# A change to a kernel

A Trainium2 kernel in Tile. Each change is traced through the code before it is run; then its result is given, and at the end why.

## The inputs

From the reference program:

~~~python
kernel_name = 'mk_cond_resid_d2_seqx_r8_4ef627'
~~~

The reference program's inputs, by name, type and shape:

~~~text
x: float32 [64, 32, 512]
itok_B_0_15: int32 [64]
itok_Bx16_0_63: int32 [64, 16]
itok_B_207_1644: int32 [64]
L0_cond_weights: float32 [16, 32, 32]
L1_cond_Wq: float32 [4096, 512]
L1_cond_Wk: float32 [1024, 512]
L1_cond_Wv: float32 [1024, 512]
L1_cond_Wo: float32 [512, 4096]
L1_cond_q_norm_w: float32 [128]
L1_cond_k_norm_w: float32 [128]
L1_cond_k_cache: float32 [64, 32, 8, 128]
L1_cond_v_cache: float32 [64, 32, 8, 128]
~~~

## The kernel

This version passes the check below. Parts that the changes do not touch are left out, as marked.

~~~python
import math
from collections import defaultdict
from contextlib import ExitStack
import numpy as np
import concourse.bass as bass
import concourse.tile as tile
from concourse import mybir
from concourse.masks import make_identity
from concourse._compat import with_exitstack
F32 = mybir.dt.float32
I32 = mybir.dt.int32
AF = mybir.ActivationFunctionType
ALU = mybir.AluOpType
AX = mybir.AxisListType
PSUM = bass.MemoryType.PSUM
DRAM = bass.MemoryType.DRAM
P = 128
B, S, HID = 64, 32, 512
D, HQ, HK = 128, 32, 8
# ... lines 20 to 22 left out
LK = L + S
NCOND = 16
BT = P // S
NT = B // BT
NHH = 2
GH = HK // NHH
QH = GH * REP
KC = HID // P
# ... lines 31 to 43 left out
SLABS = 1
# ... lines 45 to 48 left out
TRIG = 2
DEN_LOW, DEN_HIGH = 1e-15, 1e15
@with_exitstack
def cond_resid_paged_attention_kernel(
    ctx: ExitStack,
    tc: tile.TileContext,
    x: bass.AP,
    cond: bass.AP,
    lens: bass.AP,
    lens_row: bass.AP,
    pages: bass.AP,
    pages_v: bass.AP,
    w_cond: bass.AP,
    wq: bass.AP,
    wk: bass.AP,
    wv: bass.AP,
    wo: bass.AP,
    qn_w: bass.AP,
    kn_w: bass.AP,
    kt: bass.AP,
    vc: bass.AP,
    inv_freq: bass.AP,
    out: bass.AP,
):
    nc = tc.nc
    HD = D // 2
    const = ctx.enter_context(tc.tile_pool(name="const", bufs=1))
    dram = ctx.enter_context(tc.tile_pool(name="dram", bufs=1, space=DRAM))
    whole = ExitStack()
    whole.enter_context(tc.manual_schedule(engines={mybir.EngineType.SP, mybir.EngineType.PE}))
# ... lines 79 to 82 left out
    freq = const.tile([P, HD], F32, tag="freq", name="freq")
# ... lines 84 to 89 left out
    ident = const.tile([P, P], F32, tag="ident", name="ident")
    make_identity(nc, ident)
    row_i = const.tile([P, 1], I32, tag="row_i", name="row_i")
    nc.vector.tensor_scalar(row_i, part_i, S - 1, None, ALU.bitwise_and)
    row = const.tile([P, 1], F32, tag="row", name="row")
    nc.vector.tensor_copy(row, row_i)
    bds = [const.tile([P, P], F32, tag=f"bd{i}", name=f"bd{i}") for i in range(2)]
    for bd in bds:
# ... lines 98 to 104 left out
    half_pi = const.tile([P, 1], F32, tag="half_pi", name="half_pi")
# ... lines 106 to 108 left out
    def positions():
        nc.vector.memset(half_pi, math.pi / 2)
# ... lines 111 to 113 left out
    def reduced(t0, tmp):
        t1 = t0 + TRIG
        n = TRIG * HD
        ang, turns, red = (tmp[:, i, :] for i in range(3))
        nc.vector.tensor_tensor(
            ang.rearrange("p (t f) -> p t f", f=HD),
            freq.unsqueeze(1).to_broadcast([P, TRIG, HD]),
            pos[:, t0:t1].unsqueeze(2).to_broadcast([P, TRIG, HD]),
            ALU.mult,
        )
        nc.vector.tensor_scalar(turns, ang, 1.0 / TWO_PI, ROUND, ALU.mult, ALU.add)
        nc.vector.tensor_scalar(turns, turns, ROUND, None, ALU.subtract)
        nc.vector.scalar_tensor_tensor(red, turns, -C1, ang, ALU.mult, ALU.add)
        nc.vector.scalar_tensor_tensor(red, turns, -C2, red, ALU.mult, ALU.add)
        nc.vector.scalar_tensor_tensor(red, turns, -C3, red, ALU.mult, ALU.add)
        nc.vector.tensor_scalar(red, red, PI_IN, -PI_IN, ALU.min, ALU.max)
    def sines(trig, tmp):
        _, turns, red = (tmp[:, i, :] for i in range(3))
        nc.scalar.activation(trig[:, 1, :, :].rearrange("p t f -> p (t f)"), red, AF.Sin)
        nc.scalar.activation(turns, red, AF.Abs)
        nc.scalar.activation(
            trig[:, 0, :, :].rearrange("p t f -> p (t f)"),
            turns,
            AF.Sin,
            bias=half_pi,
            scale=-1.0,
        )
# ... lines 141 to 153 left out
    x1t_d = [
        dram.tile([P, KC * P], F32, tag=f"x1t_d{t}", name=f"x1t_d{t}") for t in range(NT)
    ]
    x1_d = [
        dram.tile([S, KC, BT, P], F32, tag=f"x1_d{t}", name=f"x1_d{t}") for t in range(NT)
# ... lines 159 to 169 left out
    def run(exact):
        with ExitStack() as pools:
            steps_of(exact, pools)
    def steps_of(exact, pools):
        def pool(name, bufs, **kw):
            return pools.enter_context(
                tc.tile_pool(name=f"{name}_{int(exact)}", bufs=bufs, **kw)
            )
        wpool = pool("weights", 1)
        kv = pool("kv", 1 if exact else 2)
        act = pool("act", 2)
        work = pool("work", 2)
        small = pool("small", 4)
        if exact:
# ... lines 184 to 191 left out
        uid = f"x{int(exact)}"
# ... lines 193 to 199 left out
        if exact:
# ... lines 201 to 203 left out
        wt = {}
        def load_w(kind, hh, g=0, part=slice(0, 4), eng=nc.sync):
            if kind == "q":
                src = wq[:, (hh * QH + g * REP) * D : (hh * QH + (g + 1) * REP) * D]
            elif kind == "o":
# ... lines 209 to 211 left out
            if part.start == 0:
                wt[kind, hh, g] = wpool.tile(
                    [P, 4, 512], F32, tag=f"w{kind}{g}", name=f"w{kind}{g}_{hh}_{uid}"
                )
            t = wt[kind, hh, g]
            if kind == "o" and not exact:
                src = src.rearrange("(h j p) e -> h p j e", h=REP, p=S)
                for h in range(part.start, part.stop):
                    nc.sync.dma_start(t[h * S : (h + 1) * S, :, :], src[h])
                return
            eng.dma_start(t[:, part, :], src.rearrange("(c p) e -> p c e", p=P)[:, part, :])
        def load_parts(which, hh, at):
            if 0 <= at < 2 * len(which):
                kind, g = which[at // 2]
                load_w(kind, hh, g, slice(at % 2 * 2, at % 2 * 2 + 2))
        outputs = [("o", g) for g in range(GH)]
        def conditions(t, kind):
            _, number = nc.values_load_multi_w_load_instructions(
                cond_row[:, t, :],
                engines=[kind],
                min_val=0,
                max_val=NCOND - 1,
                skip_runtime_bounds_check_because="a batch's condition is one of those there are",
            )
            return number
        def load_cond_weights(t, eng=nc.sync, kind=mybir.EngineType.SP):
            number = conditions(t, kind)
            for i in range(BT):
                blk = slice(i * S, (i + 1) * S)
                eng.dma_start(
                    bds[t % 2][blk, blk],
                    w_cond.rearrange("(n s) e -> n s e", s=S)[bass.ds(number[i], 1)].rearrange(
                        "o s e -> (o s) e"
                    ),
                )
        last_k = []
        def page_numbers(b):
            with ExitStack() as order:
                if exact and last_k:
                    order.enter_context(tc.issue_after(last_k[0]))
                _, page = nc.values_load_multi_w_load_instructions(
                    pages_sb[b : b + 1, :],
                    engines=[mybir.EngineType.SP],
                    min_val=0,
                    max_val=PAGES - 1,
                    skip_runtime_bounds_check_because="a block table names pages of the cache",
# ... lines 258 to 260 left out
        def load_k(hh, b, half):
# ... lines 262 to 264 left out
            k_raw = kv.tile(
                [P, HP, GH, PSIZE], F32, tag="k_t", name=f"k_t_{hh}_{b}_{half}_{uid}", bufs=3
            )
            for j in range(HP):
                nc.sync.dma_start(
                    k_raw[:, j, :, :].rearrange("p g r -> p (g r)"),
                    kt[hh, bass.ds(page[half * HP + j], 1)].rearrange("o d e -> (o d) e"),
                )
            return k_raw
        def load_all(hh, b):
            k_raw = kv.tile([P, NPP, GH, PSIZE], F32, tag="k_all", name=f"k_t_{hh}_{b}_{uid}")
            page = page_numbers(b)
            for j in range(NPP):
                nc.sync.dma_start(
                    k_raw[:, j, :, :].rearrange("p g r -> p (g r)"),
                    kt[hh, bass.ds(page[j], 1)].rearrange("o d e -> (o d) e"),
                )
                r, c = j % BT * PSIZE, j // BT
                ins = nc.sync.dma_start(
                    v_ring[r : r + PSIZE, c, :, 0:D],
                    vc.rearrange("(p r h) (g d) -> p h r g d", r=PSIZE, h=NHH, g=GH)[
                        bass.ds(page[j], 1), hh
# ... lines 287 to 291 left out
        def fetch(n, c, **place):
            place = place or {"tag": "raw", "bufs": RAW}
# ... lines 294 to 296 left out
            raw = work.tile([P, GH, D], F32, name=f"raw_{b}_{c}_{uid}", **place)
            nc.gpsimd.indirect_dma_start(
# ... lines 299 to 301 left out
                in_offset=bass.IndirectOffsetOnAxis(
# ... lines 303 to 306 left out
        def fill_v(b, c, raw):
# ... lines 308 to 310 left out
            if c % 2 == 0:
                both = slice(c, c + 2)
# ... lines 313 to 321 left out
        def x1_a(st):
            if st.pair is None:
                tag = "sums" if st.n and not exact else "acc"
                st.acc = work.tile([P, HID], F32, tag=tag, name=f"acc_{st.name}", bufs=2)
            else:
                i = st.n % 2
                if i == 0:
                    st.pair.read = work.tile(
                        [P, 2, HID], F32, tag="os", name=f"read_{st.name}", bufs=1
                    )
                st.acc = st.pair.read[:, i]
            src = acc_d[st.t] if st.hh else x[st.t * P : (st.t + 1) * P, :]
            nc.sync.dma_start(st.acc, src)
        def x1_t(st):
            if st.hh:
                st.x1t = work.tile([P, KC, P], F32, tag="x1t", name=f"x1t_{st.name}", bufs=1)
                nc.sync.dma_start(st.x1t.rearrange("p c q -> p (c q)"), x1t_d[st.t])
        def x1_c(st):
            if st.hh:
                return
            pm = ps_p.tile([P, KC, P], F32, tag="pp", name=f"pmix_{st.name}")
            bd = bds[st.t % 2]
            if exact:
                flat = pm.rearrange("p c q -> p (c q)")
                nc.tensor.matmul(flat, bd, st.acc, start=True, stop=True)
                nc.vector.tensor_tensor(st.acc, flat, st.acc, ALU.add)
                return
            for c in range(KC):
                nc.tensor.matmul(
                    pm[:, c, :],
                    st.acc[:, c * P : (c + 1) * P],
                    bd,
                    start=c == 0,
                    stop=c == KC - 1,
                    skip_group_check=True,
                )
# ... lines 358 to 368 stand in the diff
                return
            if exact:
                pm = ps_p.tile([P, KC, P], F32, tag="pp", name=f"px1t_{st.name}")
                for c in range(KC):
                    nc.tensor.transpose(pm[:, c, :], st.acc[:, c * P : (c + 1) * P], ident)
                x1_copy(st, pm)
                return
            nc.vector.transpose(
                st.acc.rearrange("p (j d) -> p j d", d=S),
                st.x1t.rearrange("p c (b s) -> p (c b) s", s=S),
            )
        def with_own(t):
            bd = bds[t % 2]
# ... lines 382 to 388 stand in the diff
                    st.acc[k * S : (k + 1) * S].rearrange("s (j d) -> s j d", d=S),
                )
        trigs = {}
        def new_trig(t0):
            trig = spare.get(("trig", t0))
            if trig is None:
                trig = work.tile(
                    [P, 2, TRIG, HD], F32, tag="trig", name=f"trig{t0}_{uid}", bufs=1
                )
            trigs[t0 // TRIG] = trig
            return trigs[t0 // TRIG]
        def rot_tile(st, kind):
            table = work.tile([P, 2, 2, HD], F32, tag="rot", name=f"rot_{kind}_{st.name}", bufs=4)
            st.rot[kind] = table
            return table
        def rot_tables(st, kinds=("q", "k")):
            trig = trigs[st.t // TRIG]
            c, s = trig[:, 0, st.t % TRIG, :], trig[:, 1, st.t % TRIG, :]
            for kind in kinds:
                w, table = norm_w[kind], rot_tile(st, kind)
                w1, w2 = w[:, 0:HD], w[:, HD:D]
                nc.gpsimd.tensor_tensor(table[:, 0, 0, :], w1, c, ALU.mult)
                nc.gpsimd.tensor_tensor(table[:, 0, 1, :], w2, c, ALU.mult)
                nc.vector.scalar_tensor_tensor(
                    table[:, 1, 0, :], w2, -1.0, s, ALU.mult, ALU.mult
                )
                nc.gpsimd.tensor_tensor(table[:, 1, 1, :], w1, s, ALU.mult)
        def keep_rot(st, kind, eng=nc.sync):
            eng.dma_start(rot_d[st.t, kind], st.rot[kind].rearrange("p a e f -> p (a e f)"))
        def load_rot(st, kind):
            nc.sync.dma_start(rot_tile(st, kind).rearrange("p a e f -> p (a e f)"), rot_d[st.t, kind])
        def project(st, w, name):
            pp = ps_p.tile([P, 512], F32, tag="pp", name=name)
            for c in range(KC):
                nc.tensor.matmul(
                    pp, st.x1t[:, c, :], w[:, c, :], start=(c == 0), stop=(c == KC - 1)
                )
            return pp
        def squares(pp, name):
            sq = work.tile([P, 4, D], F32, tag="w2", name=f"sq_{name}", bufs=1)
            ms = small.tile([P, 4], F32, tag="ms", name=f"ms_{name}")
            for h in range(4):
                nc.scalar.activation(
                    sq[:, h, :],
                    pp[:, h * D : (h + 1) * D],
# ... lines 434 to 437 left out
            rs = small.tile([P, 4], F32, tag="rs", name=f"rs_{name}")
            nc.gpsimd.tensor_scalar(ms, ms, EPS, None, ALU.add)
            nc.gpsimd.tensor_tensor(rs, ms, minus_half, ALU.pow)
            return rs
        def norm_rope(st, pp, name, kind, rs, to=None):
            cw, sw = st.rot[kind][:, 0], st.rot[kind][:, 1]
            p4 = pp.rearrange("p (h e f) -> p h e f", h=4, e=2)
            r = work.tile([P, 4, 2, HD], F32, tag="w1", name=f"rope_{name}", bufs=1)
            nc.vector.tensor_tensor(
                r.rearrange("p h e f -> p h (e f)"),
                pp.rearrange("p (h d) -> p h d", h=4),
# ... lines 449 to 451 left out
            u = work.tile([P, 4, 2, HD], F32, tag="w2", name=f"ropeu_{name}", bufs=1)
            for e in range(2):
                nc.vector.tensor_tensor(
                    u[:, :, e, :],
                    p4[:, :, 1 - e, :],
                    sw[:, e, :].unsqueeze(1).to_broadcast([P, 4, HD]),
# ... lines 458 to 461 left out
            def scaled():
                nc.vector.tensor_tensor(
                    rd if to is None else to,
                    rd,
                    rs.unsqueeze(2).to_broadcast([P, 4, D]),
# ... lines 467 to 470 left out
        def transposed(rd, name):
            pt = ps_p.tile([P, 4, P], F32, tag="pp", name=f"pt_{name}")
            for h in range(4):
                nc.tensor.transpose(pt[:, h, :], rd[:, h, :], ident)
            return pt
        def columns(st, bt):
            return q_ring[:, bt if exact else (st.n * BT + bt) % (BT + 1)]
        kept, in_slots = [], []
        def turn_rows(st, i, rd):
            tag = "pn" if norm_at[0] else "slab"
            part = work.tile([P, 4, P], F32, tag=tag, name=f"rows{i}_{st.name}", bufs=1)
# ... lines 482 to 486 left out
        def spread(st, bt):
            src = heads_d[st.n].rearrange("k (b d) i c -> b k d (i c)", b=BT)[bt]
            to = columns(st, bt).rearrange("p i c -> p (i c)")
            for k in range(4):
                eng = nc.gpsimd if st is steps[-1] else nc.sync
                eng.dma_start(to[k * S : (k + 1) * S], src[k])
        def by_tensor(st):
            return st.n < 2 or exact
        EARLY = {0: "z", 1: "u2", 2: "sums", 3: "os"}
        outputs_due, squared = [], []
        def finish(st, i, pp, name, kind):
            outputs_due.append((st, i, pp, name, kind))
            while outputs_due and (st.pair is None or not in_slots):
                square_next()
                norm_next()
                norm_end()
        def square_next():
            if outputs_due and not squared:
                _, _, pp, name, _ = outputs_due[0]
                squared.append(squares(pp, name))
        begun, norm_at = [], [None]
        def norm_next():
            if squared:
                st, i, pp, name, kind = outputs_due.pop(0)
                begun.append(normed(st, i, pp, name, kind, squared.pop()))
# ... lines 512 to 514 left out
        def normed(st, i, pp, name, kind, rs):
            if not by_tensor(st):
                scaled = norm_rope(st, pp, name, kind, rs)
                return lambda: turn_rows(st, i, scaled())
            if exact:
                to = rows[:, :, i, :]
            else:
                tag = EARLY.get(i, "slab")
                to = work.tile(
# ... lines 524 to 527 left out
                    bufs={"slab": SLABS, "sums": 2}.get(tag, 1),
                )
            st.rows[i] = to
            return norm_rope(st, pp, name, kind, rs, to)
        def to_columns(st, i, copy=nc.scalar.copy):
            pt = transposed(st.rows[i], f"{i}_{st.name}")
            p4 = pt.rearrange("p h (b s) -> p b h s", b=BT)
            first = 0 if exact else st.n * BT % (BT + 1)
            n = min(BT, BT + 1 - first)
            to = q_ring[:, :, i, :].rearrange("p b (h s) -> p b h s", h=4)
            copy(to[:, first : first + n], p4[:, 0:n])
            if n < BT:
                copy(to[:, 0 : BT - n], p4[:, n:BT])
        def k_a(st):
            name = f"k_{st.name}"
            finish(st, GH, project(st, wt["k", st.hh, 0], f"pp_{name}"), name, "k")
# ... lines 544 to 547 left out
        def v_product(st):
            return project(st, wt["v", st.hh, 0], f"pp_v_{st.name}")
# ... lines 550 to 552 left out
        def v_copy(st, pp):
            nc.scalar.copy(new_v(st), pp.rearrange("p (g d) -> p g d", g=GH))
        def q_a(st, g):
            name = f"q_{st.name}_{g}"
            finish(st, g, project(st, wt["q", st.hh, g], f"pp_{name}"), name, "q")
        def q_b(st, g):
            to_columns(st, g)
        SETS = [(("q", 0), ("q", 1)), (("q", 2), ("q", 3)), (("k", 0), ("v", 0))]
# ... lines 561 to 568 left out
        def pair_x(pair):
            pair.x = early.rearrange("p (i c q) -> p i c q", i=7, c=2)
            for i, st in enumerate(pair.both):
                st.x1t = pair.x[:, 2 * i : 2 * i + 2].rearrange("p a c q -> p (a c) q")
        def load_x(st):
            nc.sync.dma_start(st.x1t.rearrange("p c q -> p (c q)"), x1t_d[st.t])
        def sums_x(pair, which=(0, 1)):
# ... lines 576 to 582 left out
        def halves(hh, k):
            w0, w1 = (wt[kind, hh, g] for kind, g in SETS[k])
            flat = lambda w, i: w[:, 2 * i : 2 * i + 2, :].rearrange("p c e -> p (c e)")
            return flat(w0, 0), flat(w0, 1), flat(w1, 0), flat(w1, 1)
        def sums_tile(name):
            return work.tile([P, 2 * 512], F32, tag="sums", name=name, bufs=2)
# ... lines 589 to 591 left out
        def products(pair, k):
# ... lines 593 to 607 left out
            def bank(what):
                return ps_p.tile([P, 512], F32, tag="pp", name=f"{what}_{name}")
            def temp(what):
                return work.tile([P, 512], F32, tag=what, name=f"{what}_{name}", bufs=1)
            def add(to, a, b):
                nc.vector.tensor_tensor(to, a, b, ALU.add)
            def done(st, e, src):
                kind, g = e
                finish(st, g if kind == "q" else GH, src, f"{kind}{g}_{st.name}", kind)
# ... lines 617 to 640 left out
            def p5():
                t["c"] = bank("pc")
                product(t["c"], S1, w(T1), True)
                if values_too:
                    add(new_v(s1), p4(t["u3"]), p4(t["c"]))
                else:
                    t["u3"] = temp("u3")
                    add(t["u3"], t["c"], t["z"])
# ... lines 649 to 655 left out
            def p7():
                product(t["b"], S3, t[3])
                if values_too:
                    t["u3"] = temp("u3")
                    add(t["u3"], t["b"], t["z"])
                else:
                    add(t["u3"], t["b"], t["u3"])
                    done(s1, e1, t["u3"])
# ... lines 664 to 671 left out
        def out_proj(st, part, halfway=None):
            if part.start == 0:
                st.po = ps_p.tile([P, HID], F32, tag="pp", name=f"pout_{st.name}")
            for i in range(part.start, part.stop):
                if halfway and i == 3 * QH // 4:
                    halfway()
                nc.tensor.matmul(
                    st.po,
                    st.ot[:, i, :],
                    wt["o", st.hh, i // 4][:, i % 4, :],
# ... lines 682 to 684 left out
            if part.stop == QH:
                nc.vector.tensor_tensor(st.acc, st.po, st.acc, ALU.add)
                if exact or st is steps[-1]:
                    store(st)
        def w_out(hh, what, i, n):
            lo, hi = slice(0, HID // 2), slice(HID // 2, HID)
# ... lines 691 to 694 left out
            return wt["o", hh, i // REP][:, i % REP : i % REP + n, cols]
        def shift_o(hh, g, op=ALU.subtract):
            t = wt["o", hh, g]
            lo, hi = t[:, :, 0 : HID // 2], t[:, :, HID // 2 : HID]
            nc.vector.tensor_tensor(hi, hi, lo, op)
        class Both:
# ... lines 701 to 703 left out
            def bank(self, what):
                return ps_p.tile([P, 2, HID // 2], F32, tag="pp", name=f"{what}_{self.name}")
# ... lines 706 to 720 left out
            def add(self, st, k, a):
                to = st.acc[:, k * (HID // 2) : (k + 1) * (HID // 2)]
                nc.vector.tensor_tensor(to, a, to, ALU.add)
            def first(self, e):
# ... lines 725 to 741 left out
            def sums(self, k):
# ... lines 743 to 745 left out
                if k == 0:
                    self.x1 = work.tile(
                        [P, QH // 2, P], F32, tag="os", name=f"os_{self.name}", bufs=1
                    )
                    nc.vector.tensor_tensor(self.x1, a21, a22, ALU.add)
                elif k == 1:
# ... lines 752 to 769 left out
            def t23(self, j):
                t = work.tile([P, 2, 2, HID // 2], F32, tag="sums", name=f"ts{j}_{self.name}", bufs=2)
# ... lines 772 to 807 left out
            def plan(self, n):
                for slot, e in zip(range(3, 11), range(8)):
                    later_of(n, slot, lambda e=e: self.first(e))
                n += 1
                self.t = {}
                for k in range(3):
                    at(n, 1 + k, lambda k=k: self.sums(k))
                for slot, e in zip((3, 4, 6, 7), range(4)):
                    later_of(n, slot, lambda e=e: self.p53(e))
                at(n, 8, lambda: self.t23(0))
                for j in range(4):
                    if j:
                        later_of(n, 9 + j, lambda j=j: self.p4_of(j - 1))
                    later_of(n, 9 + j, lambda j=j: self.p67(j))
                    later_of(n, 9 + j, lambda j=j: self.t4(j))
                    if j < 3:
                        later_of(n, 9 + j, lambda j=j: self.t23(j + 1))
                later_of(n, 13, lambda: self.p4_of(3), self.last)
        def store(st):
            nc.sync.dma_start(
                out[st.t * P : (st.t + 1) * P, :] if st.hh else acc_d[st.t], st.acc
            )
        def reload(st):
            st.acc = work.tile([P, HID], F32, tag="acc", name=f"res_{st.name}", bufs=2)
            if st.hh:
# ... lines 833 to 839 stand in the diff
        def new_ot(st):
            st.ot = act.tile([P, QH, P], F32, tag="ot", name=f"ot_{st.name}", bufs=2)
        class Batch:
            def __init__(self, st, bt):
                self.st, self.bt = st, bt
                self.n = st.n * BT + bt
                self.name = f"{st.name}_{bt}"
                self.b = st.t * BT + bt
                self.k_raw, self.k, self.pr, self.po = [], {}, {}, {}
                if exact:
                    self.k_raw = load_all(st.hh, self.b)
                self.v_t = v_ring
            def load_half(self):
                self.k_raw.append(load_k(self.st.hh, self.b, len(self.k_raw)))
            def fill(self, c):
                fill_v(self.b, c, raws.pop((self.n, c)))
        def part_of(ba, j):
            if ba.n == NHH * NT * BT - 1:
                return j // 2 * 2, j % 2
            return j % 2 * 2, j // 2
        def queries(ba, g):
            return columns(ba.st, ba.bt)[:, g, :]
        def head_keys(ba, j, eng=None):
            k = spare.get(("kh", ba.n, j))
            if k is None:
                k = work.tile([P, L], F32, tag="kh", name=f"kh_{ba.name}_{j}", bufs=KH)
            g, half = part_of(ba, j)
            to = k.rearrange("p (i j r) -> p i j r", i=2, r=PSIZE)
            src = ba.k_raw[half][:, :, g : g + 2, :].rearrange("p j i r -> p i j r")
            if eng is nc.scalar:
                nc.scalar.copy(to, src)
            else:
                nc.vector.tensor_copy(to, src)
            ba.k[j] = k.rearrange("p (i c k) -> p i c k", i=2, k=P)
        def scores(ba, j):
# ... lines 875 to 886 left out
            if pr is None:
                pr = work.tile([P, VC * P], F32, tag="pr", name=f"pr_{ba.name}_{j}", bufs=2)
            pr = pr.rearrange("p (c i q) -> p c i q", c=2, i=2)
            nc.scalar.activation(pr, ps, AF.Exp, scale=SCALE)
            ba.pr[j] = pr
        def new_scores(st):
            ps = ps_p.tile([P, GH, P], F32, tag="pp", name=f"psn_{st.name}")
            for g in range(GH):
                for bt in range(BT):
                    own = slice(bt * S, (bt + 1) * S)
                    nc.tensor.matmul(
                        ps[own, g, :],
                        columns(st, bt)[:, GH, g * S : (g + 1) * S],
# ... lines 900 to 903 left out
            st.pn = work.tile([P, GH, P], F32, tag="pn", name=f"pn_{st.name}", bufs=1)
            nc.scalar.activation(st.pn, ps, AF.Exp, scale=SCALE)
        def new_values(st, g0):
            if g0 == 0:
                st.nv = work.tile(
                    [P, BT, GH, D + 1], F32, tag="nv", name=f"nv_{st.name}", bufs=1
                )
            pv = [
                ps_p.tile([P, 2, D + 1], F32, tag="pp", name=f"pnv_{st.name}_{g0}_{bt}")
                for bt in range(BT)
            ]
            for i in range(2):
                for bt in range(BT):
                    own = slice(bt * S, (bt + 1) * S)
# ... lines 918 to 924 left out
            for bt in range(BT):
                last["act"] = nc.scalar.copy(st.nv[:, bt, g0 : g0 + 2, :], pv[bt]).ins
        def values(ba, j):
            g, half = part_of(ba, j)
            if half == 0:
                ba.po[g] = ps_o.tile([P, 2, D + 1], F32, tag="po", name=f"po_{ba.name}_{j}")
            for c in range(2):
                for i in range(2):
                    nc.tensor.matmul(
                        ba.po[g][:, i, :],
                        ba.pr[j][:, c, i, :],
                        ba.v_t[:, 2 * half + c, g + i, :],
                        start=(half == 0 and c == 0 and i == 0),
                        stop=(half == 1 and c == 1),
                        skip_group_check=True,
                    )
            if half:
                both = slice(g, g + 2)
                t = ba.st.nv[:, ba.bt, both, :]
                nc.vector.tensor_tensor(t, ba.po[g], t, ALU.add)
                rd = rden[:, ba.b, both]
                nc.vector.reciprocal(rd, t[:, :, D])
                nc.vector.tensor_tensor(
                    t[:, :, 0:D],
                    t[:, :, 0:D],
                    rd.unsqueeze(2).to_broadcast([P, 2, D]),
                    ALU.mult,
                )
        def turn(ba, heads=slice(0, GH)):
            nc.vector.transpose(
                ba.st.ot[
                    :, heads.start * REP : heads.stop * REP, ba.bt * S : (ba.bt + 1) * S
                ].rearrange("p (g j) s -> p g j s", j=REP),
                ba.st.nv[:, ba.bt, heads, 0:D].rearrange("p g (j d) -> p g j d", d=S),
            )
        def exact_batch(ba, key_no):
            st, bt = ba.st, ba.bt
            vn_b = kv.tile([S, GH, D + 1], F32, tag="vn_b", name=f"vn_b_{ba.name}")
            nc.scalar.dma_start(vn_b, st.vn[bt * S : (bt + 1) * S, :, :])
# ... lines 964 to 967 left out
            for g in range(GH):
# ... lines 969 to 974 left out
                nc.tensor.matmul(
                    ps[:, L:LK],
                    q,
                    columns(st, bt)[:, GH, g * S : (g + 1) * S],
# ... lines 979 to 981 left out
                p = work.tile([P, LK], F32, tag="sm", name=f"sm_{name}")
                nm = small.tile([P, 1], F32, tag="nm", name=f"nm_{name}")
# ... lines 984 to 986 left out
                den = small.tile([P, 1], F32, tag="den", name=f"den_{name}")
                nc.scalar.activation(p, p, AF.Exp, bias=nm, scale=-1.0, accum_out=den)
                rd = small.tile([P, 1], F32, tag="rd", name=f"rd_{name}")
# ... lines 990 to 992 left out
                for c in range(VC):
                    nc.tensor.transpose(pt[:, c, :], p[:, c * P : (c + 1) * P], ident)
                po = ps_o.tile([P, 2, P], F32, tag="po", name=f"po_{name}")
                nc.tensor.transpose(po[0:S, 1, :], p[:, L:LK], ident)
                pts = work.tile([P, VC + 1, P], F32, tag="pts", name=f"pts_{name}")
                nc.scalar.copy(pts[:, 0:VC, :], pt)
                nc.scalar.copy(pts[0:S, VC, :], po[0:S, 1, :])
# ... lines 1000 to 1004 left out
                nc.tensor.matmul(
                    o, vn_b[:, g, 0:D], pts[0:S, VC, :], start=False, stop=True
                )
                nc.vector.tensor_copy(
                    st.ot[:, g * REP : (g + 1) * REP, bt * S : (bt + 1) * S],
# ... lines 1010 to 1013 left out
        if not exact:
            nc.scalar.dma_start(freq, inv_freq.partition_broadcast(P))
            nc.scalar.dma_start(cond_row, cond.rearrange("(i s) t -> s t i", s=S)[0:1])
# ... lines 1017 to 1019 left out
        if exact:
# ... lines 1021 to 1023 left out
            key_no_i = work.tile([P, LK], I32, tag="sm", name="key_no_i")
# ... lines 1025 to 1027 left out
            for st in steps:
# ... lines 1029 to 1033 left out
                        load_w("o", st.hh, g)
                if not st.hh:
                    load_cond_weights(st.t)
                x1_a(st)
                x1_t(st)
                x1_c(st)
                x1_b(st)
                if st.t % TRIG == 0:
                    tmp = work.tile([P, 3, TRIG * HD], F32, tag="w1", name=f"ang_{st.name}", bufs=1)
                    reduced(st.t, tmp)
                    sines(new_trig(st.t), tmp)
                rot_tables(st)
                k_a(st)
                k_b(st)
                v_a(st)
                for g in range(GH):
                    q_a(st, g)
                    q_b(st, g)
                new_ot(st)
                for bt in range(BT):
                    exact_batch(Batch(st, bt), key_no)
                out_proj(st, slice(0, QH))
            return
        first, second = steps[0:2]
        x1_a(first)
# ... lines 1059 to 1064 stand in the diff
        early = work.tile([P, 7 * 2 * P], F32, tag="x", name="early", bufs=1)
        spare["kh", 0, GH - 1], spare["pr", 0, 1] = early[:, 0:512], early[:, 512:1024]
        spare["trig", TRIG] = early[:, 1024:1280].rearrange("p (a t f) -> p a t f", a=2, t=TRIG)
        pages_at = early[:, 1280 : 1280 + B * VC].bitcast(I32)
        nc.scalar.dma_start(pages_at, pages_v)
        lens_at = early[:, 1280 + B * VC : 1280 + B * VC + B].bitcast(I32)
        nc.scalar.dma_start(lens_at, lens_row.partition_broadcast(P))
        load_w("q", 0, 2, eng=nc.gpsimd)
        batch = Batch(first, 0)
# ... lines 1074 to 1100 stand in the diff
        sines(new_trig(0), trig)
        rot_tables(first)
# ... lines 1103 to 1114 stand in the diff
        fetch(0, 2)
# ... lines 1116 to 1160 stand in the diff
        new_scores(first)
        scores(later, 0)
        new_values(first, 0)
        values(batch, 2)
        values(batch, 1)
        new_values(first, 2)
        for c in (0, 1):
            later.fill(c)
            fetch(1 + (c + RAW) // VC, (c + RAW) % VC)
        head_keys(later, 2)
        head_keys(later, 3)
        in_slots.append(True)
        pairs = [Pair(m) for m in range(2, NHH * NT // 2)]
        for pair in pairs:
            pair_x(pair)
        plan, ahead, after_plan = (defaultdict(list) for _ in range(3))
        def at(n, slot, *work_of):
            plan[n, slot].extend(work_of)
        def later_of(n, slot, *work_of):
            after_plan[n, slot].extend(work_of)
        def classic(st, n, v_at):
            at(n, 2, lambda: rot_tables(st))
            at(n, 3, lambda: k_a(st))
            for kind in "qk":
                at(n, 3, lambda kind=kind: keep_rot(st, kind, nc.gpsimd))
            for g in range(GH):
                at(n, 4 + g, lambda g=g: q_a(st, g))
            at(n, v_at, lambda: v_a(st))
        def input_of(st, n, load, weights, mix, turned_at):
            at(weights[0], weights[1], lambda: load_cond_weights(st.t))
            if load:
                at(load[0], load[1], lambda: x1_a(st))
            at(n, mix - 1, lambda: with_own(st.t))
            at(n, mix, lambda: x1_c(st))
            at(n, turned_at, lambda: x1_b(st), lambda: kept.append(lambda: keep_x1(st)))
        def set_of(pair, k, n, slots):
            pieces = products(pair, k)
            for slot, names in slots.items():
                for name in names.split():
                    at(n, slot, pieces[name])
        def spread_of(st, n, slots):
            for bt, slot in enumerate(slots):
                at(n, slot, lambda bt=bt: spread(st, bt))
        def angles_of(m, n, slot, until):
            tmp = []
            def angles():
                tmp.append(work.tile([P, 3, TRIG * HD], F32, tag="w1", name=f"ang{m}", bufs=1))
                reduced(m * TRIG, tmp[0])
            at(n, slot, angles)
            at(n, until, lambda: sines(new_trig(m * TRIG), tmp[0]))
        def tables_of(pair, kind, n, slot):
            for i, st in enumerate(pair.both):
                if st.hh:
                    at(n, slot, lambda st=st: load_rot(st, kind))
                else:
                    at(n, slot + i, lambda st=st: rot_tables(st, kind))
                    at(n, slot + i, lambda st=st: keep_rot(st, kind, nc.gpsimd))
# ... lines 1218 to 1225 stand in the diff
            0,
            14,
            lambda: to_columns(second, 2, by_vector),
            lambda: to_columns(second, 3, by_vector),
        )
        input_of(steps[2], 0, (-1, 0), (-1, 0), 14, 15)
        classic(steps[2], 1, 13)
        input_of(steps[3], 1, (1, 11), (1, 6), 14, 15)
        classic(steps[3], 2, 8)
        for st in steps[2:4]:
            spread_of(st, st.n - 1, (9, 10, 11))
            ahead[st.n - 1, BT - 1].append(lambda st=st: spread(st, BT - 1))
        for pair in pairs:
            s0, s1 = pair.both
            n = s0.n - 2
            if n == 2:
                input_of(s0, 2, (1, 15), (1, 15), 4, 5)
                input_of(s1, 2, None, (2, 2), 6, 7)
                ahead[2, 1].append(lambda st=s1: x1_a(st))
                at(2, 8, lambda: shift_w(0, 0))
                at(2, 9, lambda pair=pair: sums_x(pair))
                angles_of(2, 1, 9, 9)
                tables_of(pair, "q", 2, 8)
                tables_of(pair, "k", 3, 2)
                set_of(pair, 0, 2, {9: "t2", 10: "1", 11: "6 2 t3", 12: "5 t4", 13: "3 7", 14: "4"})
# ... lines 1251 to 1304 left out
        def count(hh):
            rd = rden.rearrange("p n g -> p (n g)")
            good = work.tile([P, NT * BT * GH], F32, tag="w1", name=f"good{hh}", bufs=1)
# ... lines 1308 to 1311 left out
        valued, turned = (batch, GH - 1), [batch]
        new_ot(first)
        batches = {0: batch, 1: later, 2: after}
# ... lines 1315 to 1325 left out
        x1_a(steps[2])
        load_cond_weights(2)
# ... lines 1328 to 1346 left out
        def out_parts(n, slot):
            if n - 1 not in alone:
                where = ()
            elif n in classic_parts:
# ... lines 1351 to 1363 left out
        for st in steps:
            for bt in range(0 if st.n else 1, BT):
# ... lines 1366 to 1368 left out
                for g in range(GH):
# ... lines 1370 to 1375 left out
                    while copied <= min(this.n * GH + g + KH, NHH * NT * BT * GH - 1):
                        head_keys(batches[copied // GH], copied % GH)
# ... lines 1378 to 1385 left out
                    own = slot - (st is steps[-1])
                    if own == 0:
                        new_scores(st)
                    if slot < GH and valued is not None:
                        values(*valued)
# ... lines 1391 to 1406 left out
                    for part in out_parts(st.n, slot):
                        out_proj(steps[st.n - 1], slice(2 * part, 2 * part + 2))
# ... lines 1409 to 1425 left out
                    if slot == 15 and st is steps[-1]:
                        reload(st)
                    if slot >= GH and valued is not None:
                        values(*valued)
# ... lines 1430 to 1439 left out
        turn(turned[0], slice(0, 2))
        values(*valued)
        turn(turned[0], slice(2, GH))
        def in_range():
            count(NHH - 1)
            ones = small.tile([P, 1], F32, tag="rs", name="ones")
            nc.vector.memset(ones, 1.0)
            total = small.tile([P, 1], F32, tag="ms", name="total")
            nc.vector.tensor_reduce(total, counts, AX.X, ALU.add)
            pc = ps_p.tile([1, 1], F32, tag="pp", name="pcount")
# ... lines 1450 to 1453 left out
        def last_output(st):
            po = ps_p.tile([P, HID], F32, tag="pp", name=f"pout_{st.name}")
            for k in range(2):
                cols = slice(k * (HID // 2), (k + 1) * (HID // 2))
                for i in range(QH):
                    if k == 0 and i == 3 * QH // 4:
                        in_range()
                    nc.tensor.matmul(
                        po[:, cols],
                        st.ot[:, i, :],
                        wt["o", st.hh, i // REP][:, i % REP, cols],
# ... lines 1465 to 1468 left out
                nc.vector.tensor_tensor(st.acc[:, cols], po[:, cols], st.acc[:, cols], ALU.add)
                nc.sync.dma_start(out[st.t * P : (st.t + 1) * P, cols], st.acc[:, cols])
# ... lines 1471 to 1478 left out
def _laid_out(i):
    c = np.ascontiguousarray
    by_token = lambda a: c(np.repeat(a, S).reshape(NT, P).T)
    bt = i["itok_Bx16_0_63"]
    return {
        "x": c(i["x"]).reshape(B * S, HID),
# ... lines 1485 to 1489 left out
        "w_cond": c(i["L0_cond_weights"]).reshape(NCOND * S, S),
# ... lines 1491 to 1504 left out
def kernel(**inputs):
# ... lines 1506 to 1516 left out
    args.append(nc.dram_tensor("out_0_dram", (B * S, HID), F32, kind="ExternalOutput").ap())
# ... lines 1518 to 1520 left out
    return r.results[0]["out_0_dram"].reshape(B, S, HID)
~~~

## The check

Each version is built for the chip and then run in the instruction-level simulator with its race detector on. The run must end, and the outputs must be finite and agree with the reference within bounds. A version can fail by a data race, a semaphore race, a deadlock, NaN or inf, wrong values, a read of memory that it has not written, or a refusal by the build. The simulator fills memory that was never written with NaN and refuses most reads of bytes that still belong to an earlier tile. Tile gives a tile its slot at its first write; tiles of one tag take their slots in the order in which the code first writes them, while other ready work may be reordered; a deadlock over slots is found when the kernel is built.

## Change 1, to the kernel above

~~~diff
--- before.py
+++ after.py
@@ -358,11 +358,18 @@
             x1_copy(st, pm)
         def x1_copy(st, pm):
             if st.pair is None:
+                tag = "x1t" if exact else "acc" if st.n == 1 else "u3"
                 st.x1t = work.tile(
-                    [P, KC, P], F32, tag="x1t" if exact else "u3", name=f"x1t_{st.name}", bufs=1
+                    [P, KC, P],
+                    F32,
+                    tag=tag,
+                    name=f"x1t_{st.name}",
+                    bufs=2 if tag == "acc" else 1,
                 )
             nc.scalar.copy(st.x1t, pm)
-            if st.n or exact:
+            if st.pair is not None:
+                keep_x1t(st, nc.gpsimd)
+            elif st.n or exact:
                 kept.append(lambda: keep_x1t(st, nc.sync))
         def x1_b(st):
             if st.hh:
@@ -382,7 +389,7 @@
             nc.vector.tensor_tensor(bd, bd, ident, ALU.add)
         def keep_x1t(st, eng):
             eng.dma_start(x1t_d[st.t], st.x1t.rearrange("p c q -> p (c q)"))
-        def keep_x1(st, eng=nc.sync):
+        def keep_x1(st, eng=nc.gpsimd):
             for k in range(4):
                 eng.dma_start(
                     x1_d[st.t][:, :, :, k * S : (k + 1) * S].rearrange("s c b d -> s (c b) d"),
@@ -833,7 +840,7 @@
                 nc.sync.dma_start(st.acc, acc_d[st.t])
                 return
             for b in range(BT):
-                nc.sync.dma_start(
+                nc.gpsimd.dma_start(
                     st.acc[b * S : (b + 1) * S].rearrange("s (c d) -> s c d", c=KC),
                     x1_d[st.t][:, :, b, :],
                 )
@@ -1059,6 +1066,7 @@
         w_all = work.tile([S, NCOND, S], F32, tag="pr", name="w_all", bufs=2)
         nc.sync.dma_start(w_all, w_cond.rearrange("(n s) e -> s n e", s=S))
         load_w("q", 0, 0)
+        x1_a(second)
         load_w("q", 0, 1)
         nc.scalar.dma_start(lens_sb, lens)
         load_w("k", 0, eng=nc.gpsimd)
@@ -1074,27 +1082,28 @@
         batch.load_half()
         batch.load_half()
         load_w("v", 0)
-        x1_a(second)
         def keep_warm(n):
             warm = ps_p.tile([P, P], F32, tag="pp", name="warm")
             for _ in range(n):
                 nc.tensor.matmul(warm, ident, ident, start=True, stop=True)
         keep_warm(WARM)
-        number = conditions(0, mybir.EngineType.DVE)
-        for i in range(BT):
-            blk = slice(i * S, (i + 1) * S)
-            nc.vector.tensor_tensor(
-                bds[0][blk, blk],
-                w_all[:, bass.ds(number[i], 1), :].rearrange("p o e -> p (o e)"),
-                ident[0:S, 0:S],
-                ALU.add,
-            )
+        def pick_weights(t):
+            number = conditions(t, mybir.EngineType.DVE)
+            for i in range(BT):
+                blk = slice(i * S, (i + 1) * S)
+                nc.vector.tensor_tensor(
+                    bds[t][blk, blk],
+                    w_all[:, bass.ds(number[i], 1), :].rearrange("p o e -> p (o e)"),
+                    ident[0:S, 0:S],
+                    ALU.add,
+                )
+        pick_weights(0)
         x1_c(first)
         keep_warm(6)
-        load_cond_weights(1)
         load_w("q", 0, 3)
         later = Batch(first, 1)
         later.load_half()
+        pick_weights(1)
         positions()
         trig = work.tile([P, 3, TRIG * HD], F32, tag="w1", name="trig0", bufs=1)
         reduced(0, trig)
@@ -1103,12 +1112,9 @@
         nc.vector.memset(vn_bufs[0][:, :, D : D + 1], 1.0)
         nc.vector.memset(vn_bufs[1][:, :, D : D + 1], 1.0)
         cached_rows(pages_at, lens_at)
-        trig = work.tile([P, 3, TRIG * HD], F32, tag="w1", name="trig1", bufs=1)
-        reduced(TRIG, trig)
-        q_a(first, 0)
-        sines(new_trig(TRIG), trig)
-        table = small.tile([P, 1], F32, tag="rs", name="table")
-        nc.scalar.activation(table, half_pi, AF.Exp)
+        pp = project(first, wt["q", 0, 0], "pp_q_first")
+        x1_c(second)
+        finish(first, 0, pp, f"q_{first.name}_0", "q")
         fetch(0, 0)
         fetch(0, 1)
         k_a(first)
@@ -1116,45 +1122,50 @@
         keep_x1t(first, nc.gpsimd)
         for kind in "qk":
             keep_rot(first, kind, nc.gpsimd)
-        q_a(first, 1)
+        pp = project(first, wt["q", 0, 1], "pp_q_first_1")
+        finish(first, 1, pp, f"q_{first.name}_1", "q")
+        trig = work.tile([P, 3, TRIG * HD], F32, tag="nv", name="trig1", bufs=1)
         q_a(first, 2)
         fetch(0, RAW, tag="pn", bufs=1)
+        rot_tables(second)
         q_b(first, 0)
-        head_keys(batch, 0, nc.scalar)
-        head_keys(batch, 2, nc.scalar)
         k_b(first)
-        head_keys(batch, 1, nc.scalar)
+        k_a(second)
+        for j in (0, 1):
+            head_keys(batch, j, nc.scalar)
+        reduced(TRIG, trig)
+        q_b(first, 1)
+        q_a(second, 0)
+        for j in (2, 3):
+            head_keys(batch, j, nc.scalar)
+        sines(new_trig(TRIG), trig)
+        table = small.tile([P, 1], F32, tag="rs", name="table")
+        nc.scalar.activation(table, half_pi, AF.Exp)
         later.load_half()
-        head_keys(batch, 3, nc.scalar)
         for part in (0, 1, 2):
             load_parts(outputs, 0, part)
         after = Batch(first, 2)
         after.load_half()
         new = v_product(first)
-        q_b(first, 1)
         scores(batch, 0)
         for c in (0, 1):
             batch.fill(c)
             fetch(1, c)
         v_copy(first, new)
-        x1_b(first)
-        keep_x1(first, nc.gpsimd)
-        with_own(1)
-        x1_c(second)
+        for st in (first, second):
+            x1_b(st)
+            keep_x1(st, nc.gpsimd)
         batch.fill(2)
         fetch(1, 2)
         batch.fill(3)
         scores(batch, 2)
-        values(batch, 0)
         q_a(first, 3)
         q_b(first, 2)
+        q_a(second, 1)
         head_keys(later, 0, nc.scalar)
         head_keys(later, 1, nc.scalar)
         after.load_half()
-        rot_tables(second)
-        k_a(second)
-        x1_b(second)
-        keep_x1(second, nc.gpsimd)
+        values(batch, 0)
         q_b(first, 3)
         scores(batch, 1)
         scores(batch, 3)
@@ -1218,8 +1229,8 @@
         by_vector = nc.vector.tensor_copy
         for kind in "qk":
             at(0, 5, lambda kind=kind: keep_rot(second, kind))
-        for g in range(GH):
-            at(0, 4 + g, lambda g=g: q_a(second, g))
+        for g in (2, 3):
+            at(0, 3 * g - 1, lambda g=g: q_a(second, g))
         at(0, 12, lambda: to_columns(second, GH), lambda: to_columns(second, 0, by_vector))
         at(0, 13, lambda: v_a(second), lambda: to_columns(second, 1, by_vector))
         at(
~~~

### Trace

1. Hunks in order.
- `x1_copy`: `x1t` of step 1 moves from tag `u3` to `acc` (bufs 2). Paired steps write `x1t_d` at once from gpsimd.
- `keep_x1` default queue, and `reload` from `x1_d`: sync to gpsimd.
- `x1_a(second)` is issued earlier on sync.
- `pick_weights(t)` replaces the inline code and serves `bds[1]` too. `load_cond_weights(1)` and `with_own(1)` go.
- `trig1` moves from tag `w1` to `nv`.
- `x1_c(second)`, `rot_tables(second)`, `k_a(second)`, `q_a(second, 0)` and `q_a(second, 1)` move forward. `head_keys(batch, …)` runs 0, 1, 2, 3 instead of 0, 2, 1, 3. `values(batch, 0)` moves back behind `scores(batch, 2)`.
- In the plan, `q_a(second, g)` remains only for g = 2 and 3, at slots 3g-1 = 5 and 8.

2. Is `bds[1]` complete before `x1_c(second)`? The old path wrote the blocks by DMA and then added `ident`. `pick_weights(1)` writes `bds[t][blk, blk]` as `w_all[...] + ident[0:S, 0:S]` for blk 0:32, 32:64, 64:96, 96:128, so the removed add is inside it and happens once. Blocks off the diagonal come from the `for bd in bds` setup, whose body is left out but loops over both. Legality: both SBUF inputs start at partition 0, one quadrant, so the Trainium skill's hazard of two inputs in different quadrants does not arise. Only the output block moves.

3. Does `w_all` survive? It takes one of two `pr` slots. Next in `pr` come `scores(batch, 0)` (other slot) and `scores(batch, 2)`, which takes the `w_all` slot; both follow `pick_weights(1)` in the code. `scores(batch, 1)` uses `spare["pr", 0, 1]`. `scores(batch, 3)` needs a slot again: `values(batch, 0)`, printed before it, frees the first. `scores(batch, 2)` takes the `w_all` slot and `values(batch, 0)` still stands ahead of `scores(batch, 3)`, so moving `values(batch, 0)` behind `scores(batch, 2)` closes no cycle in `pr`.

4. Tag `acc`, two slots. First writes in order: `first.acc`, `x1t` of second (by `nc.scalar.copy(st.x1t, pm)`), then the `reload` tiles. Shape [128, 4, 128] is 512 floats, the same as `acc`, so no growth. A reload of first needs one slot: `first.acc` ends with `x1_c(first)`, `x1_b(first)` and its `keep_x1`, all before the loop. A reload of second must find a further slot: `x1t` of second ends at `v_a(second)` in (0, 13) and the queued `keep_x1t`; first's reload tile ends with the `store` that follows its output projection, in the next step's slots. The exact reload slots and the draining of `kept` are left out. With the printed first/second order, no printed consumer of `x1t` waits on a reload.

5. Does taking `second` off `u3` break `first`? `first.x1t` stays in `u3` through `q_a(first, 3)`. The next classic user is steps[2], mixed at (0, 14). Separation only removes a wait. For n = 2 and 3 the expression still gives `u3`; for `exact`, `x1t` with bufs 1.

6. Rows of first and second share tags through `EARLY`. Is each freed in PE order before second needs it?
- k, `slab`: `k_b(first)` precedes `k_a(second)`.
- q0, `z`: `q_b(first, 0)` precedes `q_a(second, 0)`.
- q1, `u2`: `q_b(first, 1)` precedes `q_a(second, 1)`.
- q2, `sums`: the order is second.acc, first.rows[2], steps[2].acc, second.rows[2] at (0, 5). Second.acc ends at `keep_x1(second)` before the loop; first.rows[2] ends at `q_b(first, 2)`.
- q3, `os`: `q_b(first, 3)` precedes slot 8.
The order was rearranged exactly along these releases.

7. Could `trig1` in `nv` collide with `nv_first`? `trig1` is 3·128 = 384 floats against 4·4·129 = 2064, so the slot is not enlarged. It is written by `reduced(TRIG, trig)` after `positions()`, last read in `sines(new_trig(TRIG), trig)`, and `new_values(first, 0)` comes later. The sines land in `early[:, 1024:1280]`, disjoint from `early[:, 0:512]`, `early[:, 512:1024]` and the pages from 1280.

8. `rot_tables(second)` moved: t = 1 gives `trigs[0]`, filled by `sines(new_trig(0), trig)` earlier. Tag `rot` has 4 buffers: q and k of first, q and k of second, exactly four. Both `k_a(second)` and `q_a(second, 0)` read `st.rot` after it. `rs` with 4 buffers is reused in code order, each released by its own norm; `table` has no later reader to hold it.

9. Head keys. `k_t` has three buffers: batch half 0, batch half 1, later half 0. `part_of` gives half 0 for j = 0, 1 and half 1 for j = 2, 3. All four copies are now printed before `later.load_half()` and the first `after.load_half()`, so both halves get released. The second `after.load_half()` needs later's half 0, read by `head_keys(later, 0)` and `head_keys(later, 1)`, printed before it.

10. Suspicion: with `kh` taken in order 0, 1, 2, does `head_keys(later, 1)` wait on `scores(batch, 1)`, printed later on PE, while sync waits for that copy? `KH` is left out. If it is 3, `scores(batch, 0)` and `scores(batch, 2)` have freed two buffers, and slots come from a pool of free ones, so later's 0 and 1 take those two. PE work up to `scores(batch, 1)` needs no sync load issued after `after.load_half()`, but it needs the scalar copy of `q_b(first, 3)`, printed behind `head_keys(later, 1)`, so a wait on `scores(batch, 1)` would not be harmless.

11. PSUM `pp`: `project(first, q0)` is held across `x1_c(second)`, two tiles. Pm of second is drained by a scalar copy to a free `acc` slot. `finish` then drains the first. No PE instruction between them needs a later result.

12. Queues. `reload` on gpsimd reads `x1_d` written by `keep_x1` on gpsimd. The Trainium skill says two DMAs on one queue are not ordered by it; the order comes from the tile dependency on `x1_d`, which Tile turns into semaphores. The immediate `keep_x1t(st, nc.gpsimd)` for pairs follows the scalar copy of the same tile, and `load_x` reads the tracked `x1t_d`. `kept` receives fewer items; its draining lines are left out.

13. Values: `q_a(second)` is called for g = 0, 1 early and 2, 3 in the plan, all before `to_columns(second, …)` at slots 12 to 14. None is lost or doubled, and `k_a(second)` occurs once.

14. Weighing: no printed line gives a fault. The riskiest new access is `x1t` of second in the shared `acc` slots; it is closed by `bufs=2 if tag == "acc"` with `first.acc` finished by `keep_x1` before the loop. The residual risk is a slot deadlock through unseen reload or `kept` positions. The forecast is a pass.

Verdict before the run: it passes the check (chance of passing: 77 in 100).

### Result

The version passed the check.

## Why change 1 passed

A near version deadlocked:

~~~text
DeadlockException: Deadlock detected!
Tile x1t_1_x0_461 (needed by I-462, InstTensorCopy from kernel.py::364) is waiting for a slot of tag 'u3' of pool 'work_0' (bufs=1); all of that tag's slots are held by x1t_0_x0_341.
Tile pp_q_0_x0_2_540 (needed by I-541, InstMatmult from kernel.py::425) is waiting for a slot of tag 'pp' of pool 'ps_p_0' (bufs=4); all of that tag's slots are held by pmix_1_x0_456, pp_k_0_x0_488, pp_q_first_1_517, pp_q_first_451.
Tile k_t_0_1_1_x0_657 (needed by I-658, InstDMACopy from kernel.py::269) is waiting for a slot of tag 'k_t' of pool 'kv_0' (bufs=3); all of that tag's slots are held by k_t_0_0_0_x0_292, k_t_0_0_1_x0_301, k_t_0_1_0_x0_385.
[cut]
~~~

From that version to this one:

~~~diff
--- before.py
+++ after.py
@@ -359,6 +359,11 @@
         def x1_copy(st, pm):
             if st.pair is None:
+                tag = "x1t" if exact else "acc" if st.n == 1 else "u3"
                 st.x1t = work.tile(
-                    [P, KC, P], F32, tag="x1t" if exact else "u3", name=f"x1t_{st.name}", bufs=1
+                    [P, KC, P],
+                    F32,
+                    tag=tag,
+                    name=f"x1t_{st.name}",
+                    bufs=2 if tag == "acc" else 1,
                 )
             nc.scalar.copy(st.x1t, pm)
~~~

The easiest place to break is where `second`'s mixed input is stored while `first`'s is still in use. `x1_c(second)` and `k_a(second)` now stand before `v_product(first)` and `q_a(first, 3)`, which still read `first.x1t`.

With `tag="u3"` and `bufs=1`, the copy into `second`'s tile must wait until every reader of `first`'s has run. But PE is listed in `manual_schedule`, so `k_a(second)`, which needs that copy, stands ahead of those readers, and that order alone would close a ring.

The near version's message shows the first link: `x1t_1_x0_461` waits for `u3`, held by `x1t_0_x0_341`. PE stops even earlier: `pp_q_0_x0_2_540`, the product of `q_a(first, 2)`, finds all four `pp` slots held, one by `pmix_1_x0_456`, which only that copy drains. The three other held banks were likely waiting behind the stalled copy on ACT; the message is cut. The `k_t` wait is likely a consequence, since the head key copies also stand behind.

`tag = "x1t" if exact else "acc" if st.n == 1 else "u3"` with `bufs=2 if tag == "acc" else 1` gives the copy a slot at once: `first.acc` holds one of two and `second.acc` lies in `sums`. The rule (a tile waits until its tag's holder is released) is shown by the message; the order comes from the code.

On a chip. No chip run of this version is shown, and a pass in the simulator leaves that open.

The trace in hindsight. The diff contradicts one claim in steps 1 and 3: `values(batch, 0)` already stood behind `scores(batch, 2)` before the change, and it moves further back, behind `q_a(second, 1)` and the second `after.load_half()`. Step 11 decided it: "drained by a scalar copy to a free `acc` slot" is the line that keeps `pp` and PE moving. Step 4 counts the tag correctly: 4·128 = 512 floats, two slots, `first.acc` and then `second`'s `x1t`.

Step 5 is too weak: "Separation only removes a wait" leaves out that with `k_a(second)` moved ahead of `v_product(first)` and `q_a(first, 3)`, that wait could never end. No step names this ring, so the reason is reached only in part.

Step 4 rested on unseen `reload` slots, step 10 on an unseen `KH`, and step 12 on the unseen draining of `kept`; the pass settles that none of them deadlocks at build.

To carry over. When a later step's matmuls are moved ahead of an earlier step's on an engine kept in program order, check each single-buffer tag both steps share: if the earlier tile still has readers behind moved work that needs the later tile, the later tile needs another slot, or those readers must be put ahead of that work.
